# A change to a kernel

A Trainium2 kernel in raw Bass. Each change is traced through the code before it is run; then its result is given, and at the end why.

## The inputs

From the reference program:

~~~python
kernel_name = 'mk_xattn_ffn_d2_seqx_r4_5add20'
~~~

The reference program's inputs, by name, type and shape:

~~~text
x: float32 [4, 512, 256]
ctx_1024: float32 [4, 512, 256]
L0_xattn_W_diff: float32 [256, 256]
L0_xattn_b_diff: float32 [256]
L0_xattn_ln_g: float32 [256]
L0_xattn_ln_b: float32 [256]
L0_xattn_W1: float32 [1024, 256]
L0_xattn_b1: float32 [1024]
L0_xattn_W2: float32 [256, 1024]
L0_xattn_b2: float32 [256]
L0_ffn_W_in: float32 [256, 256]
L0_ffn_b_in: float32 [256]
L0_ffn_W_gate: float32 [256, 8]
L0_ffn_b_gate: float32 [8]
L0_ffn_W1: float32 [8, 256, 1024]
L0_ffn_b1: float32 [8, 1024]
L0_ffn_W2: float32 [8, 1024, 256]
L0_ffn_b2: float32 [8, 256]
L0_ffn_W_out: float32 [256, 256]
L0_ffn_b_out: float32 [256]
L1_xattn_Wq: float32 [256, 256]
L1_xattn_bq: float32 [256]
L1_xattn_Wk: float32 [256, 256]
L1_xattn_bk: float32 [256]
L1_xattn_Wv: float32 [256, 256]
L1_xattn_bv: float32 [256]
L1_xattn_Wo: float32 [256, 256]
L1_xattn_bo: float32 [256]
L1_ffn_w_red: float32 [256, 16]
L1_ffn_wg: float32 [8, 16]
L1_ffn_W1: float32 [8, 256, 512]
L1_ffn_b1: float32 [8, 512]
L1_ffn_W2: float32 [8, 512, 256]
L1_ffn_b2: float32 [8, 256]
~~~

## The kernel

This version passes the check below. Parts that the changes do not touch are left out, as marked.

~~~python
import numpy as np
import concourse.bass as bass
from concourse import mybir
from contextlib import ExitStack
from itertools import islice
F32 = mybir.dt.float32
F32R = mybir.dt.float32r
F16 = mybir.dt.float16
I32 = mybir.dt.int32
U32 = mybir.dt.uint32
ALU = mybir.AluOpType
ACT = mybir.ActivationFunctionType
AX = mybir.AxisListType
NB, TB, P, D = 4, 4, 128, 256
NT = NB * TB
S = 512
E = 8
TOK = 128
N0 = (2 * NT * P + E * (TOK - 1)) // TOK
N1 = (NT * P + E * (TOK - 1)) // TOK
H0, H1 = 1024, 512
NH, HD = 16, 16
WS = 64.0
K = 1024
# ... lines 25 to 31 left out
    def wait_ge(self, sem, value):
        if value > self.seen.get(sem.name, 0):
            self.eng.wait_ge(sem, value)
            self.seen[sem.name] = value
class Steps:
    def __init__(self, sem):
        self.sem, self.n, self.last = sem, {}, None
    def up(self, name):
        self.n[name] = self.n.get(name, 0) + 1
        self.last = (self.sem(name), self.n[name])
        return self.sem(name), 1
# ... lines 43 to 45 left out
        self.mm, self.ev, self.before = (full, use), (out, use), (out, use - 1)
# ... lines 47 to 60 left out
def weave(*gens):
    gens = [g for g in gens if g is not None]
    while gens:
        for g in list(gens):
            if next(g, gens) is gens:
# ... lines 66 to 84 left out
class Zone:
    def __init__(self, nc, start, length):
        self.nc, self.start, self.end, self.at = nc, start, start + length, start
    def __call__(self, name, *shape, dt=F32):
        t = self.nc.alloc_sbuf_tensor_at(name, list(shape), dt, offset=self.at)
        n = 2 if dt == F16 else 4
        for s in shape[1:]:
            n *= s
        self.at += n + (-n) % 32
        assert self.at <= self.end, (name, shape, self.at - self.end)
        return t
def build(nc, a, out):
    ctx = ExitStack()
    with ctx:
        sems = {}
        def sem(name):
            if name not in sems:
                sems[name] = ctx.enter_context(nc.semaphore("s_" + name))
            return sems[name]
        b0 = nc.sbuf_base + (-nc.sbuf_base) % 64
        PZ = Zone(nc, b0, 40 * K)
        WA = Zone(nc, PZ.end, 20 * K)
        SZ = Zone(nc, WA.end, 19 * K)
        MZ = Zone(nc, SZ.end, 128 * K)
        assert MZ.end <= nc.sbuf_usable_end
# ... lines 110 to 113 left out
        bgate = PZ("bgate", 128, E)
# ... lines 115 to 118 left out
        Wg = PZ("Wg", 128, 2, E)
# ... lines 120 to 123 left out
        pp, b1m = PZ("pp", 128, 16), PZ("b1m", 128, 64)
        U, ones = PZ("U", 128, 128), PZ("ones", 128, 128)
        io8, ioj = PZ("io8", 128, E), PZ("ioj", 128, 32)
# ... lines 127 to 131 left out
        tei0 = [PZ(f"tei0_{i}", 1, N0) for i in range(3)]
# ... lines 133 to 135 left out
        LNZ = Zone(nc, SZ.start + 16 * K, 3 * K)
# ... lines 137 to 141 left out
        tv, trash = TZ("tv", 128, 2, NT), TZ("trash", 128, N0)
        prow, qrow, qmask = TZ("prow", 128, 8), TZ("qrow", 128, 4), TZ("qmask", 128, 2, E)
        gi0, di0, gi1, di1 = (TZ(n, 128, k) for n, k in (("gi0", N0), ("di0", N0), ("gi1", N1), ("di1", N1)))
        TQ, TC, LQ, LC = (MZ(n, 128, 4, D) for n in ("TQ", "TC", "LQ", "LC"))
        DT = [MZ(f"DT{i}", 128, 2, S) for i in range(2)]
        LT = [MZ(f"LT{i}", 128, 2, S) for i in range(2)]
        ET = [MZ(f"ET{i}", 128, 4, S) for i in range(2)]
        CT = [MZ(f"CT{i}", 128, 4, D + 1) for i in range(2)]
        UB = [MZ(f"UB{i}", 128, D) for i in range(2)]
        UT = [MZ(f"UT{i}", 128, 2, 128) for i in range(2)]
        UZ = MZ("UZ", 128, 4, D)
        XB = MZ("XB", 128, 4, D)
        stage = [MZ.at + 4 * K, MZ.at + 8 * K, MZ.at + 12 * K]
        Q = [MZ(f"Q{i}", 128, 4, D) for i in range(3)]
        HT = [MZ(f"HT{i}", 128, 2, 2, S, dt=F16) for i in range(2)]
        gt_at = MZ.at
        G32 = [MZ(f"G32_{i}", 128, S) for i in range(2)]
        GT = [MZ(f"GT{i}", 128, 2, S, dt=F16) for i in range(8)]
        FZ = Zone(nc, MZ.at, MZ.end - MZ.at)
        gz = Zone(nc, gt_at, 40 * K)
        KVC = [gz(f"KVC{i}", 128, 2, S) for i in range(2)]
        KHL = [gz(f"KHL{i}", 128, 2, S, dt=F32R) for i in range(2)]
        VAB = gz("VAB", 128, 4, NH, 32)
        SR0 = [gz(f"SR0_{i}", 128, CH) for i in range(3)]
        SR = [FZ(f"SR{i}", 128, CH) for i in range(4)]
        SRS = [nc.alloc_sbuf_tensor_at(f"SRs{i}", [128, CH], F32, offset=o) for i, o in enumerate(stage)]
        lgz, top, idxu = FZ("lgz", 128, NT, E), FZ("top", 128, NT, 8), FZ("idxu", 128, NT, 8)
        lnm = [stats(FZ, f"m{i}", 4) for i in range(2)]
        XZ = Zone(nc, SZ.start, 16 * K)
        XN = XZ("XN", 128, 4, D)
        XTH = XZ("XTH", 128, 4, D)
        HL = XZ("HL", 128, 4, 2 * D, dt=F16)
        b2m0 = nc.alloc_sbuf_tensor_at("b2m0", [128, E * D], F32, offset=WA.start)
        SRW = [nc.alloc_sbuf_tensor_at(f"SRW{i}", [128, CH], F32, offset=WA.start + 4 * i * K) for i in range(3)]
        class Experts:
            def __init__(self, L, starts, hc, n, func, b1, b2, te, rings):
                self.L, self.hc, self.n, self.func, self.b1, self.b2, self.te = L, hc, n, func, b1, b2, te
# ... lines 179 to 187 stand in the diff
                self.ob = [rings(f"ob{L}_{i}", 128, D) for i in range(3)]
                self.m32 = [rings(f"m32_{L}_{i}", 128, 4, TOK) for i in range(2)]
                self.mh = [rings(f"mh{L}_{i}", 128, 4, TOK, dt=F16) for i in range(k)]
                self.ml = [rings(f"ml{L}_{i}", 128, 4, TOK, dt=F16) for i in range(k)]
                self.rows = nc.dram_tensor(f"rows{L}", (NT * P, 2 * D), F16, kind="Internal").ap()
                self.outs = nc.dram_tensor(f"outs{L}", (2 * NT * P + n * TOK, D), F32, kind="Internal").ap()
        class Split2:
            def __init__(self, *zones):
                self.zones = zones
            def __call__(self, name, *shape, dt=F32):
                n = 2 if dt == F16 else 4
                for s in shape[1:]:
# ... lines 200 to 206 stand in the diff
                self.L, self.ns, self.n, self.te, self.gi, self.di = L, ns, n, te, gi, di
                self.idxf = small(f"idxf{L}", 128, ns, 4)
                self.O, self.tmp = small(f"O{L}", 128, ns, 4, E), small(f"tmp{L}", 128, ns, 4, E)
                self.M, self.Mc, self.ms = small(f"M{L}", 128, 4, E, dt=F16), small(f"Mc{L}", 128, E, dt=F16), small(f"ms{L}", 128, E)
                self.rank, self.ri, self.kk, self.rl = (small(f"{x}{L}", 128, ns, 4) for x in ("rank", "ri", "kk", "rl"))
                self.rf, self.qf = small(f"rf{L}", 128, ns, 4), small(f"qf{L}", 128, ns, 4)
                self.cnt, self.tiles, self.be, self.b2 = (small(f"cnt{L}", 128, E), small(f"tiles{L}", 128, E), small(f"be{L}", 128, 2, E),
                                                          small(f"b2_{L}", 128, 2))
                self.sel, self.le, self.V = small(f"sel{L}", 128, n, dt=F16), small(f"le{L}", 128, n, dt=F16), small(f"V{L}", 128, 128, dt=F16)
                self.a1, self.a2, self.a3 = (small(f"a{i}_{L}", 128, n) for i in range(3))
                self.Q, self.R = big(f"Qh{L}", 128, ns * 4, 128, dt=F16), big(f"Rh{L}", 128, ns * 4, 128, dt=F16)
        R0 = Routing(0, 2, N0, FZ, XZ, tei0, gi0, di0)
        GB = [nc.alloc_sbuf_tensor_at(f"GB{b}", [128, 4, 2, D], F32, offset=MZ.start + (32 + 8 * b if b < 2 else 96 + 8 * b) * K) for b in range(NB)]
        cz = Split2(Zone(nc, WA.start, 18 * K), Zone(nc, SZ.start, 16 * K))
        MO = [cz(f"MO{i}", 128, 4, D) for i in range(2)]
        MT = [cz(f"MT{i}", 128, 2, S) for i in range(2)]
        AT = Zone(nc, MZ.start, 128 * K)
# ... lines 224 to 226 left out
        EZ = Split2(Zone(nc, WA.start, 18 * K), Zone(nc, SZ.start, 16 * K))
        EX = [EZ(f"EX{i}", 128, 2, S) for i in range(8)]
        LZ = Zone(nc, bin_off, K)
        ln3 = [stats(LZ, "a0", 4), stats(LZ, "a1", 12)]
        shift = [LZ("shift0", 128, 4), LZ("shift1", 128, 12)]
        MT_off, QHL_off, CX_off = WA.start + 18 * K, AT.at, AT.at + 4 * K
# ... lines 233 to 237 left out
        last_zone = AT.at
        MTR = nc.alloc_sbuf_tensor_at("MTR", [128, S], F32R, offset=MT_off)
        AZ = Zone(nc, SZ.start + 16 * K, 3 * K)
# ... lines 241 to 243 left out
        kd = nc.dram_tensor("kd", (NB, 2, 128, 2, S), F32, kind="Internal").ap()
        qd = nc.dram_tensor("qd", (NB, 2, 128, 2, S), F32, kind="Internal").ap()
        md = nc.dram_tensor("md", (NB, NH, S), F32, kind="Internal").ap()
        vd = nc.dram_tensor("vd", (NB, 128, 4, NH, 32), F32, kind="Internal").ap()
        BZ = Zone(nc, bc_off, 5 * K)
        b1m1, wgT, wgt = BZ("b1m1", 128, 32), BZ("wgT", 16, E), BZ("wgt", E, 64)
        lgz1, top1, idxu1 = BZ("lgz1", 128, NT, E), BZ("top1", 128, NT, 8), BZ("idxu1", 128, NT, 8)
        scr = BZ("scr", 128, NT)
        tei1 = [BZ(f"tei1_{i}", 1, N1) for i in range(3)]
        exz = BZ("exz", 128, NT, E)
        lng1 = [stats(BZ, f"g{i}", 4) for i in range(2)]
        HZ1 = Zone(nc, MZ.start + 16 * K, 16 * K)
        HL1 = HZ1("HL1", 128, 4, 2 * D, dt=F16)
        R1 = Routing(1, 1, N1, HZ1, HZ1, tei1, gi1, di1)
        VA_off = MZ.start + 80 * K
        SR1 = [nc.alloc_sbuf_tensor_at(f"SR1_{i}", [128, CH], F32, offset=VA_off + 4 * K * i) for i in range(2)]
        SR2 = [nc.alloc_sbuf_tensor_at(f"SR2_{i}", [128, CH], F32, offset=VA_off + 4 * K * i) for i in range(4)]
        XT1 = nc.alloc_sbuf_tensor_at("XT1", [128, 2, S], F32, offset=QHL_off)
# ... lines 262 to 268 stand in the diff
        bank_ap |= {"p0": PB[0][:, :], "p2": PB[1][:, :]}
        xv = a["x"].rearrange("b (t p) d -> b p t d", p=128)
        cv = a["ctx_1024"].rearrange("b (t p) d -> b p t d", p=128)
        ov = out.rearrange("b (t p) d -> p (b t) d", p=128)
        ring_of, uses = {}, {}
        for name, ids, total in (
                ("T", [0, 1], 14 * NB), ("S", [2, 3, 4], 14 * NB), ("Y", [5, 6, 7], 23 * NB + 3),
                ("eX0", [0, 1], N0), ("eU0", [2, 3, 4], 2 * N0), ("eD0", [5, 6, 7], N0), ("cT", [4, 5], 2 * NB), ("cY", [6, 7], 4 * NB),
                ("M", ["p0", "p2"], (32 + 2 + 4 + 3 + 6) * NB + 7 * (NB - 1) + 1), ("S2", [4, 5, 6], 64 * NB), ("o", [7], 4 * NB), ("R", [4, 5, 6, 7], 7 + 2),
                ("eX1", [0, 1], N1), ("eU1", [2, 3, 4], N1), ("eD1", [5, 6, 7], N1)):
            ring_of[name] = ids, [uses.get(BANK[i], 0) for i in ids], total
            for k, i in enumerate(ids):
                uses[BANK[i]] = uses.get(BANK[i], 0) + (total + len(ids) - 1 - k) // len(ids)
        def ring(name):
            return Ring(bank_ap, sem, *ring_of[name])
# ... lines 284 to 293 stand in the diff
                      m=(blocks(E0.w1h, E0.w1l, a["w1m0"]), SR + SRS, turn(8, 4) + [4, 5, 6, 0, 1, 2, 3, 4]),
                      p=(blocks(E0.w2h, E0.w2l, a["w2m0"]), SRW + SR[1:], [0, 1, 2, 3, 4, 5, 0, 1, 2, 4, 5, 0, 1, 2, 0, 1]),
                      n=(blocks(E1.w1h, E1.w1l, a["w1m1"]), SR1, turn(8, 2)), o=(blocks(E1.w2h, E1.w2l, a["w2m1"]), SR2, turn(8, 4)))
        chunk_dma, chunk_at, slot_of, loaded_chunks, split_chunks = {}, {}, {}, {}, 0
        for tag in "ampno":
            chunks, _, turns = splits[tag]
            chunk_at[tag] = split_chunks
            for i in range(len(chunks)):
                slot = slot_of[tag, i] = ("p" if tag == "p" else "w") + str(turns[i])
                loaded_chunks[slot] = loaded_chunks.get(slot, 0) + 16
                chunk_dma[tag, i] = (sem("d_" + slot), loaded_chunks[slot])
            split_chunks += len(chunks)
        def hi_token(tag, i):
            return sem("w_hi"), chunk_at[tag] + i + 1
        def lo_token(tag, i=-1):
            return sem("w_lo"), chunk_at[tag] + (i if i >= 0 else len(splits[tag][0]) - 1) + 1
        def tile_dma(what, L, j):
            k = 4 if what == "x" else 3
            return sem(f"d_e{what}{j % k}"), 16 * (j // k + 1 + (0, (N0 + k - 1 - j % k) // k)[L])
# ... lines 313 to 325 left out
        def order(p):
# ... lines 327 to 351 left out
            ex = p["experts"](E0)
# ... lines 353 to 391 left out
            ex = p["experts"](E1)
# ... lines 393 to 396 left out
        def sync_program(sync):
# ... lines 398 to 400 left out
            def load(name, o, i):
                n[name] = n.get(name, 0) + 16
                return sync.dma_start(o, i).then_inc(sem("d_" + name), 16)
# ... lines 404 to 421 left out
            def loads2():
# ... lines 423 to 430 left out
                load("wb", b1m[:, :], a["b1m0"])
# ... lines 432 to 434 left out
                load(f"c{b % 2}", CT[b % 2][:, :, 0:D], cv[b])
                yield from pause(16)
            def kv(b):
                yield from pause(6)
                if b + 2 < NB:
                    kv_load(b + 2)
            def split(tag):
                chunks, ring, turns = splits[tag]
                def fetch(i):
                    if tag == "m" and i == 8:
                        w.wait_ge(sem("h_lo"), NB)
                        w.wait_ge(sem("x1"), NB - 1)
                    if tag == "p" and i == 3:
                        w.wait_ge(*lo_token("m"))
                    if turns[i] in turns[:i]:
# ... lines 450 to 456 stand in the diff
                if tag == "p":
                    w.wait_ge(sem("x1"), NB)
                if tag == "n":
                    w.wait_ge(bO.banks[0][2], bO.base[0] + 4 * (NB - 1))
                if tag == "o":
                    w.wait_ge(bO.banks[0][2], bO.base[0] + 4 * NB)
                for i in range(ahead):
                    fetch(i)
                yield
                for i in range(len(chunks)):
                    yield
                    if i + ahead < len(chunks):
                        fetch(i + ahead)
                    yield
            def experts(M):
                yield
                if M.L == 0:
                    w.wait_ge(*lo_token("p"))
                    load("b2", b2m0[:, :], a["L0_ffn_b2"].rearrange("e d -> (e d)").partition_broadcast(128))
            def combine(b):
                all_out(w, E0)
                for s in range(2):
                    r0 = (s * NT + 4 * b) * P
                    load(f"g{b}", GB[b][:, :, s, :], E0.outs[r0:r0 + S].rearrange("(t p) d -> p t d", p=128))
# ... lines 481 to 491 left out
            def load_half(b, half):
# ... lines 493 to 498 left out
                sv = kd[b].rearrange("q (j r b) c n -> j q r (b c) n", j=2, r=16)
                for j in range(2):
                    for g, x in enumerate((0, 1, 0)):
                        r0 = 64 * j + 16 * g
                        load(f"ks{b % 2}{half}", KS[b % 2][r0:r0 + 16, sl, :].bitcast(F32), sv[j, x][:, sl])
# ... lines 504 to 517 left out
            def maxima(b, ahead=None):
                for half in range(2):
                    for t in range(4):
                        if ahead is not None and (half, t) == (1, 3):
# ... lines 522 to 533 left out
            def attend_loads():
                w.wait_ge(sem("xo"), NB)
                load("we", b1m1[:, :], a["b1m1"])
# ... lines 537 to 566 left out
            def attend_done():
                w.wait_ge(*lo_token("n"))
                w.wait_ge(bO.banks[0][2], bO.base[0] + 4 * NB)
                load("b2", b2m1[:, :], a["L1_ffn_b2"].rearrange("e d -> (e d)").partition_broadcast(128))
            def finish():
                all_out(w, E1)
                for b in range(NB):
                    load(f"g{b}", GB1[b][:, :, :], E1.outs[b * S:b * S + S].rearrange("(t p) d -> p t d", p=128))
# ... lines 575 to 583 left out
        def tensor_program(pe):
# ... lines 585 to 588 left out
            def transpose4(r, tiles):
                k = r.take()
                w.wait_ge(*k.before)
                for i, t in enumerate(tiles):
                    ins = pe.transpose(k.ap[0:t.shape[1], i * 128:(i + 1) * 128], t, ident[:, :])
# ... lines 594 to 649 left out
            def mlp(b):
                w.wait_ge(sem("h_hi"), b + 1)
                w.wait_ge(sem("h_lo"), b + 1)
                w.wait_ge(*lo_token("a", 1))
                for hc in range(8):
# ... lines 655 to 657 left out
                    for n, (wt, i, c) in enumerate(seq):
                        off = c * H0 + hc * 128
                        ins = pe.matmul(k.ap, wt[:, off:off + 128], HT[b % 2][:, i, c, :], start=n == 0, stop=n == 5)
                    ins.then_inc(k.full, 1)
                    yield
                w.wait_ge(*lo_token("a"))
                for t in range(4):
                    k = Y.take()
                    w.wait_ge(*k.before)
                    for hc in range(8):
                        w.wait_ge(sem("g_lo"), 8 * b + hc + 1)
                        for n, (i, x) in enumerate(((0, 0), (0, 1), (1, 0))):
                            ins = pe.matmul(k.ap[:, 0:D], GT[hc][:, i, t * 128:(t + 1) * 128], W2x[x][:, hc * D:(hc + 1) * D],
                                            start=hc == 0 and n == 0, stop=hc == 7 and n == 2)
# ... lines 672 to 674 left out
            def project(r, src, wi, c):
                k = r.take()
                w.wait_ge(*k.before)
                for kk in range(2):
                    ins = pe.matmul(k.ap[:, 0:S], Wqkv[:, wi, kk, c * 128:(c + 1) * 128], src[:, kk, :], start=kk == 0, stop=kk == 1)
# ... lines 680 to 693 left out
            def moe_pre(b):
# ... lines 695 to 717 left out
                for t in range(4):
                    for c in range(2):
                        ins = pe.matmul(k.ap[:, t * E:(t + 1) * E], xt[:, c, t * 128:(t + 1) * 128], Wg[:, c, :], start=c == 0, stop=c == 1)
# ... lines 721 to 734 left out
            def ranks(r, b, y):
# ... lines 736 to 739 left out
                for t in range(4):
                    c = slice(t * E, (t + 1) * E)
# ... lines 742 to 745 left out
                for t in range(4):
                    pe.matmul(k.ap[:, 4 * E:5 * E], oh[:, :], r.M[:, t, :], start=t == 0, stop=False)
                pe.matmul(k.ap[:, 4 * E:5 * E], oh[:, :], r.Mc[:, :], start=False, stop=True).then_inc(k.full, 1)
# ... lines 749 to 757 left out
            def route(r):
                if r is R1:
                    for x in (S2, o):
                        x.rest(w)
                y = Y if r is R0 else R
# ... lines 763 to 770 left out
            def experts(M):
                L, hc_n = M.L, M.hc
# ... lines 773 to 775 left out
                def load(j):
                    k = eX.take()
                    w.wait_ge(*k.before)
                    w.wait_ge(sem("idh"), 1)
                    w.wait_ge(*tile_dma("x", L, j))
                    kh = k.ap.bitcast(F16).rearrange("p (c n) -> p c n", c=8)
                    for c in range(4):
                        ins = pe.transpose(kh[:, c, :], M.xr[j % 4][:, c * 128:(c + 1) * 128], identh[:, :])
                    ins.then_inc(k.full, 1)
                    return k
                def up(j):
                    if j == 0:
                        w.wait_ge(*lo_token("mn"[L]))
                    w.wait_ge(*kx[j].ev)
                    for hc in range(hc_n):
                        if hc % 4 == 0:
                            k = eU.take()
                            w.wait_ge(*k.before)
                        hi, lo = M.w1h[hc::hc_n], M.w1l[hc::hc_n]
                        seq = [(hi[0], 0), (hi[1], 1), (hi[0], 2), (hi[1], 3), (lo[0], 0), (lo[1], 1)]
                        h4 = hc % 4
                        for i, (wt, xc) in enumerate(seq):
                            ins = pe.matmul(k.ap[:, h4 * TOK:(h4 + 1) * TOK], wt[:, bass.ds(regs[j], 128)], M.xt[j % 2][:, xc, :],
                                            start=i == 0, stop=i == 5)
                        if h4 == 3:
                            ins.then_inc(k.full, 1)
                        yield
                def down(j):
                    if j == 0:
                        w.wait_ge(*lo_token("po"[L]))
                    k = eD.take()
                    w.wait_ge(*k.before)
                    for hc in range(hc_n):
# ... lines 809 to 817 stand in the diff
                kx = {j: load(j) for j in range(2)}
                w.wait_ge(*te_at[L])
                regs = [pe.value_load(M.te[0][0:1, j:j + 1].bitcast(I32), min_val=0, max_val=(E - 1) * 128) for j in range(M.n)]
                yield
                lag = LAG[L]
                for j in range(M.n + lag):
                    ups = up(j) if j < M.n else nothing()
                    downs = down(j - lag) if j >= lag else nothing()
                    next(ups, None)
                    weave(ups, downs)
                    if j + 2 < M.n:
                        kx[j + 2] = load(j + 2)
                if L == 0:
                    for x in (eX, eU, eD):
                        x.rest(w)
            def combine(b):
# ... lines 834 to 941 left out
            def wg_norm():
# ... lines 943 to 945 left out
                pe.transpose(k.ap[0:16, 0:E], wgt[:, 32:48], ident[0:E, 0:E]).then_inc(k.full, 1)
            def gate(b):
# ... lines 948 to 963 left out
                for t in range(4):
                    ins = pe.matmul(k.ap[:, t * E:(t + 1) * E], XR1[:, t * 128:(t + 1) * 128], wgT[:, :], start=True, stop=True)
# ... lines 966 to 976 left out
        def scalar_program(act):
# ... lines 978 to 982 left out
            def read_out(r, dst, f=ACT.Copy, view=lambda x: x, **kw):
# ... lines 984 to 986 left out
            def pre(b):
# ... lines 988 to 1000 left out
                for src, dst, o in ((TQ, LQ, 0), (TC, LC, 4)):
                    for t in range(4):
                        ins = act.activation(dst[:, t, :], src[:, t, :], ACT.Ln, scale=rr8[i][:, 8 + o + t:9 + o + t],
# ... lines 1004 to 1012 left out
            def s_exp(b):
                for mc in range(4):
                    read_out(Sx, ET[b % 2][:, mc, :], ACT.Exp, scale=-1.0 / 16)
# ... lines 1016 to 1028 left out
            def mlp(b):
                if b == 0:
# ... lines 1031 to 1033 left out
                    w.wait_ge(*lo_token("a"))
                for hc in range(8):
                    w.wait_ge(sem("g_lo"), max(8 * b + hc - 1, 0))
                    read_out(Sx, G32[hc % 2][:, :], ACT.Gelu, bias=pp[:, 4 + hc:5 + hc], scale=1.0 / WS)
# ... lines 1038 to 1045 left out
                    k = Sx.take()
                    w.wait_ge(*k.mm)
                    w.wait_ge(sem(f"d_kw{c}"), 16 * b)
                    act.activation(KHL[c][:, 0, :], k.ap, ACT.Identity, bias=pp[:, 14 + c:15 + c]).then_inc(sem("k_hi"), 1)
                    yield
                for t in range(4):
                    Y.take()
                    yield
            def split(tag):
                chunks, bufs, turns = splits[tag]
                yield
                if tag == "p":
                    w.wait_ge(sem("x1"), NB)
                    w.wait_ge(*lo_token("m"))
                for i, (_, hi, _) in enumerate(chunks):
                    if tag == "m" and i == 8:
# ... lines 1062 to 1068 stand in the diff
                yield from pause(MP)
                xt = XTH[:, :, :].rearrange("p a n -> p (a n)").rearrange("p (c n) -> p c n", c=2)
                for c in range(2):
                    read_out(T, xt[:, c, :])
                yield from pause(2)
                for t in range(4):
                    kh = Y.take()
                    if t % 2:
                        yield
                w.wait_ge(*kh.ev)
                w.wait_ge(sem("d_hl0"), 16 * b)
                act.activation(HL[:, :, 0:D], XN[:, :, :], ACT.Copy).then_inc(sem("x_hi0"), 1)
                for c in range(2):
                    read_out(T, xt[:, c, :])
                yield from pause(2)
# ... lines 1084 to 1092 left out
            def route(r):
                te_at[r.L] = (Y if r is R0 else R).take().ev
                (Y if r is R0 else R).skip(1)
                if r is R0:
# ... lines 1097 to 1101 left out
            def experts(M):
                L, hc_n = M.L, M.hc
# ... lines 1104 to 1107 left out
                for j in range(M.n):
                    reg = act.value_load(M.te[1][0:1, j:j + 1].bitcast(I32), min_val=0, max_val=(E - 1) * hc_n)
                    for g in range(hc_n // 4):
                        x = j * (hc_n // 4) + g
# ... lines 1112 to 1114 left out
                        for h4 in range(4):
                            ins = act.activation(M.m32[x % 2][:, h4, :], k.ap[:, h4 * TOK:(h4 + 1) * TOK], M.func,
                                                 bias=M.b1[:, bass.ds(reg + 4 * g + h4, 1)], scale=1.0 / WS)
# ... lines 1118 to 1121 left out
            def combine(b):
                yield
                for t in range(4):
# ... lines 1125 to 1127 left out
                    act.activation(MO[b % 2][:, t, :], GB[b][:, t, 0, :], ACT.Copy, scale=ww[:, 0, tt:tt + 1]).then_inc(sem("mo_a"), 1)
# ... lines 1129 to 1134 left out
            def qprep(b):
# ... lines 1136 to 1139 left out
                for t in range(4):
                    ins = act.activation(XQ[:, t, :], X[:, 4 * b + t, :], ACT.Identity, scale=nt[:, at + t:at + t + 1], bias=sh[:, at + t:at + t + 1])
# ... lines 1142 to 1160 left out
            def attend(b, tails):
                for n in range(32):
# ... lines 1163 to 1165 left out
                    for i in range(2):
                        k = S2.take()
                        w.wait_ge(*k.mm)
                        act.activation(EX[m % len(EX)][:, i, :], k.ap, ACT.Exp, scale=0.25).then_inc(k.out, 1)
# ... lines 1170 to 1192 left out
            def gate(b):
# ... lines 1194 to 1202 left out
                act.activation(HL1[:, :, 0:D], XQ[:, :, :], ACT.Copy).then_inc(sem("x_hi1"), 1)
                yield
                w.wait_ge(*k.mm)
                act.activation(XR1[:, :], k.ap[0:16, 0:S], ACT.Copy).then_inc(k.out, 1)
# ... lines 1207 to 1217 left out
        def vector_program(v):
# ... lines 1219 to 1264 left out
            def pre(b):
# ... lines 1266 to 1268 left out
                for t in range(4):
                    ins = v.tensor_scalar(q[:, t, :], X[:, 4 * b + t, :], *sc[t], ALU.subtract, ALU.mult)
# ... lines 1271 to 1284 left out
                for src, o in ((TQ, 0), (TC, 4)):
                    for t in range(4):
                        ins = v.tensor_scalar(src[:, t, :], src[:, t, :], r[:, 8 + o + t:9 + o + t], r[:, 16 + o + t:17 + o + t], ALU.mult, ALU.add)
                ins.then_inc(*c.up("v"))
                w.wait_ge(*c.last)
                v.tensor_tensor(TQ[:, :, :], TQ[:, :, :], TC[:, :, :], ALU.subtract).then_inc(*c.up("dif"))
# ... lines 1291 to 1298 left out
            def rest(b):
# ... lines 1300 to 1319 left out
                for t in range(4):
                    ins = v.tensor_scalar(z[:, t, :], q[:, t, :], *sc[t], ALU.subtract, ALU.mult)
# ... lines 1322 to 1330 left out
                hi = HT[b % 2][:, 0, :, :].rearrange("p c (t n) -> p c t n", t=4)
                for cc in range(2):
                    ins = v.tensor_copy(hi[:, cc], zc[:, cc])
                ins.then_inc(*c.up("h_hi"))
                yield
            def mlp(b):
# ... lines 1337 to 1341 left out
                for hc in range(8):
                    k = Sx.take()
                    w.wait_ge(*k.ev)
                    v.tensor_copy(GT[hc][:, 0, :], G32[hc % 2][:, :]).then_inc(*c.up("g_hi"))
# ... lines 1346 to 1348 left out
                for t in range(4):
                    k = Y.take()
                    w.wait_ge(*k.mm)
                    v.scalar_tensor_tensor(out=q[:, t, :], in0=k.ap[:, 0:D], scalar=1.0 / WS, in1=q[:, t, :], op0=ALU.mult, op1=ALU.add).then_inc(k.out, 1)
# ... lines 1353 to 1355 left out
                for t in range(4):
                    ins = v.scalar_tensor_tensor(out=XB[:, t, :], in0=q[:, t, :], scalar=sc[t][0], in1=lng, op0=ALU.subtract, op1=ALU.mult)
# ... lines 1358 to 1364 left out
            def kv(b):
                for cc in range(2):
                    k = Sx.take()
                    w.wait_ge(sem("k_hi"), 2 * b + cc + 1)
                    w.wait_ge(sem(f"d_kw{cc}"), 16 * b)
                    v.scalar_tensor_tensor(out=KHL[cc][:, 1, :], in0=k.ap, scalar=pp[:, 14 + cc:15 + cc], in1=KHL[cc][:, 0, :].bitcast(F32),
                                           op0=ALU.add, op1=ALU.subtract).then_inc(k.out, 1)
                    yield
                for t in range(4):
                    k = Y.take()
                    w.wait_ge(*k.mm)
                    w.wait_ge(sem("d_vw"), 16 * b)
                    v.tensor_tensor(VAB[:, t, :, 0:16], k.ap[:, 0:D].rearrange("p (h d) -> p h d", d=16), bv.rearrange("p (h d) -> p h d", d=16),
                                    ALU.add).then_inc(k.out, 1)
                    yield
            def split(tag):
                chunks, bufs, turns = splits[tag]
                yield
                for i, (_, hi, lo) in enumerate(chunks):
                    yield
# ... lines 1385 to 1391 stand in the diff
                w.wait_ge(sem("x_lo0"), b)
                for t in range(4):
                    ins = v.tensor_scalar(XN[:, t, :], X[:, 4 * b + t, :], *sc[t], ALU.subtract, ALU.mult)
                ins.then_inc(*c.up("xn"))
                yield from pause(MP)
                T.skip(2)
                yield from pause(2)
                w.wait_ge(sem("d_wb"), 9 * 16)
                for t in range(4):
                    k = Y.take()
                    w.wait_ge(*k.mm)
                    v.tensor_tensor(XN[:, t, :], k.ap[:, 0:D], bin_[:, :], ALU.add).then_inc(k.out, 1)
                    if t % 2:
                        yield
                T.skip(2)
                yield from pause(2)
                k = Y.take()
                w.wait_ge(*k.mm)
                v.tensor_tensor(lgz[:, 4 * b:4 * b + 4, :], k.ap[:, 0:4 * E].rearrange("p (t e) -> p t e", e=E),
                                bgate[:, :].unsqueeze(1).to_broadcast([128, 4, E]), ALU.add).then_inc(k.out, 1)
# ... lines 1412 to 1427 left out
            def tables():
                k = Y.take()
                pi, sh, lo = (prow[:, i:i + 1] for i in range(3))
# ... lines 1431 to 1442 left out
                v.tensor_single_scalar(lo.bitcast(I32), pi.bitcast(I32), 15, ALU.bitwise_and)
                v.tensor_scalar(tv[:, 0, :], ioj[:, 0:NT], 128.0, p1, ALU.mult, ALU.add)
                v.tensor_scalar(trash[:, :], iotah[:, 0:N0], 128.0, pt, ALU.mult, ALU.add).then_inc(*c.up("v"))
# ... lines 1446 to 1448 left out
                v.tensor_copy(qk, lo.bitcast(I32)).then_inc(*c.up("v"))
# ... lines 1450 to 1453 left out
            def onehot(r, idx):
# ... lines 1455 to 1459 left out
                for s in range(ns):
                    ins = v.tensor_tensor(r.O[:, s], io8[:, :].unsqueeze(1).to_broadcast([128, 4, E]),
                                          r.idxf[:, s, :].unsqueeze(2).to_broadcast([128, 4, E]), ALU.is_equal)
# ... lines 1463 to 1468 left out
            def place(r, b, y):
                k, ns, last = y.take(), r.ns, b == NB - 1
                ranks = k.ap[:, 0:4 * E].rearrange("p (t e) -> p t e", e=E)
# ... lines 1472 to 1497 left out
                if last:
                    v.tensor_scalar(r.cnt[:, :].bitcast(I32), k.ap[:, 4 * E:5 * E], 127.0, None, ALU.add, ALU.bypass).then_inc(k.out, 1)
# ... lines 1500 to 1504 left out
                    v.tensor_tensor(r.be[:, :, :], qmask[:, :, :], r.cnt[:, :].unsqueeze(1).to_broadcast([128, 2, E]), ALU.mult).then_inc(*c.up("v"))
# ... lines 1506 to 1509 left out
                    v.tensor_scalar(r.sel[:, :], iotah[:, 0:r.n], r.b2[:, 0:1], qrow[:, 1:2], ALU.subtract, ALU.is_equal).then_inc(*c.up(f"sel{r.L}"))
# ... lines 1511 to 1523 left out
            def route(r):
# ... lines 1525 to 1534 left out
                v.tensor_scalar(r.gi[:, :].bitcast(U32), r.a1[:, :], 1.0, 0.0, ALU.subtract, ALU.max).then_inc(*c.up(f"gi{L}"))
                w.wait_ge(*k1.mm)
                hc = E0.hc if L == 0 else E1.hc
                for i, f in enumerate((128, hc, D)):
                    ins = v.tensor_scalar(r.te[i][:, :].bitcast(I32), k1.ap[0:1, 0:r.n], float(E - 1), float(f), ALU.min, ALU.mult)
# ... lines 1540 to 1547 left out
                if L == 0:
                    v.tensor_tensor(d01[:, :], top[:, :, 1], top[:, :, 0], ALU.subtract).then_inc(*c.up("d01"))
# ... lines 1550 to 1555 left out
                else:
                    v.tensor_tensor(exz[:, :, :], lgz1[:, :, :], top1[:, :, 0:1].to_broadcast([128, NT, E]), ALU.subtract).then_inc(*c.up("exz"))
# ... lines 1558 to 1561 left out
            def experts(M):
                L, hc_n = M.L, M.hc
                eX, eU, eD = ring(f"eX{L}"), ring(f"eU{L}"), ring(f"eD{L}")
                w.wait_ge(*c.last)
                def load(j):
                    k = eX.take()
                    w.wait_ge(*k.mm)
                    v.tensor_copy(M.xt[j % 2][:, :, :], k.ap.bitcast(F16)[:, 0:4 * TOK].rearrange("p (c n) -> p c n", c=4)).then_inc(k.out, 1)
                def up(j, gs):
                    for g in gs:
                        x = j * (hc_n // 4) + g
                        k = eU.take()
                        m, h, l = M.m32[x % 2], M.mh[x % len(M.mh)], M.ml[x % len(M.ml)]
                        w.wait_ge(*k.ev)
                        v.tensor_copy(h[:, :, :], m[:, :, :]).then_inc(*c.up("v"))
                        w.wait_ge(*c.last)
                        v.tensor_tensor(l[:, :, :], m[:, :, :], h[:, :, :], ALU.subtract).then_inc(*c.up(f"mid{L}"))
                def down(j):
                    if j == 0:
                        w.wait_ge(sem("d_b2"), 16 * (L + 1))
                    reg = v.value_load(M.te[2][0:1, j:j + 1].bitcast(I32), min_val=0, max_val=(E - 1) * D)
                    k = eD.take()
                    w.wait_ge(*k.mm)
# ... lines 1585 to 1590 stand in the diff
                yield
                w.wait_ge(*c.last)
                lag, gs = LAG[L], range(hc_n // 4)
                for j in range(M.n + lag):
                    if j < M.n:
                        up(j, gs[:-1])
                    if j + 2 < M.n:
                        load(j + 2)
                    if j >= lag:
                        down(j - lag)
                    if j < M.n:
                        up(j, gs[-1:])
            def combine_begin():
                all_out(w, E0)
                v.memset(MTR[64:65, :].bitcast(F32), 1.0).then_inc(*c.up("rows"))
            def combine(b):
# ... lines 1607 to 1631 left out
            def qprep(b):
# ... lines 1633 to 1636 left out
                for cc in range(2):
# ... lines 1638 to 1640 left out
                    v.scalar_tensor_tensor(out=QHL[cc][:, 1, :], in0=k.ap[:, 0:S], scalar=pp[:, 12 + cc:13 + cc], in1=QHL[cc][:, 0, :].bitcast(F32),
                                           op0=ALU.add, op1=ALU.subtract).then_inc(k.out, 1)
# ... lines 1643 to 1693 left out
            def wg_norm():
# ... lines 1695 to 1699 left out
                rsqrt(wgt[:, 16:17], 1, wgt[:, 20:24], parts=E)
# ... lines 1701 to 1710 left out
                v.tensor_copy(wgT[:, :], k.ap[0:16, 0:E]).then_inc(k.out, 1)
            def gate(b):
# ... lines 1713 to 1715 left out
                for t in range(4):
                    ins = v.tensor_scalar(XQ[:, t, :], X[:, 4 * b + t, :], *sc[t], ALU.subtract, ALU.mult)
# ... lines 1718 to 1728 left out
                v.tensor_copy(lgz1[:, 4 * b:4 * b + 4, :], k.ap[:, 0:4 * E].rearrange("p (t e) -> p t e", e=E)).then_inc(k.out, 1)
# ... lines 1730 to 1755 left out
        def pool_program(pool):
            w = Waits(pool)
            Sx, Y = ring("S"), ring("Y")
            def pre(b):
                yield from pause(9)
                w.wait_ge(sem("ln"), b + 1)
                pool.tensor_tensor(LQ[:, :, :], LQ[:, :, :], LC[:, :, :], ALU.subtract).then_inc(sem("lgr"), 1)
# ... lines 1763 to 1773 left out
            def rest(b):
# ... lines 1775 to 1786 left out
                hi, lo = (HT[b % 2][:, i, :, :].rearrange("p c (t n) -> p c t n", t=4) for i in range(2))
                for c in range(2):
                    ins = pool.tensor_tensor(lo[:, c], zc[:, c], hi[:, c], ALU.subtract)
                ins.then_inc(sem("h_lo"), 1)
                yield
            def mlp(b):
                for hc in range(8):
                    Sx.take()
                    w.wait_ge(sem("g_hi"), 8 * b + hc + 1)
                    pool.tensor_tensor(GT[hc][:, 1, :], G32[hc % 2][:, :], GT[hc][:, 0, :], ALU.subtract).then_inc(sem("g_lo"), 1)
# ... lines 1797 to 1813 left out
            def moe_pre(b):
# ... lines 1815 to 1819 left out
                pool.tensor_tensor(HL[:, :, D:2 * D], XN[:, :, :], HL[:, :, 0:D], ALU.subtract).then_inc(sem("x_lo0"), 1)
                w.wait_ge(sem("x_lo0"), b + 1)
                pool.dma_start(E0.rows[b * S:b * S + S].rearrange("(t p) d -> p t d", p=128), HL[:, :, :]).then_inc(sem("d_hl0"), 16)
# ... lines 1823 to 1830 left out
            def experts(M):
                L, r = M.L, (R0, R1)[M.L]
                eX, eD = ring(f"eX{L}"), ring(f"eD{L}")
                def fetch(j):
                    if j >= 4:
                        w.wait_ge(*eX.take().mm)
                    pool.indirect_dma_start(out=M.xr[j % 4][:, :], out_offset=None, in_=M.rows,
                                            in_offset=bass.IndirectOffsetOnAxis(ap=r.gi[:, j:j + 1].bitcast(U32), axis=0)
                                            ).then_inc(tile_dma("x", L, j)[0], 16)
                def store(j):
                    w.wait_ge(*eD.take().ev)
                    pool.indirect_dma_start(out=M.outs, out_offset=bass.IndirectOffsetOnAxis(ap=r.di[:, j:j + 1].bitcast(U32), axis=0),
                                            in_=M.ob[j % 3][:, :], in_offset=None).then_inc(tile_dma("o", L, j)[0], 16)
# ... lines 1844 to 1859 left out
            def qprep(b):
# ... lines 1861 to 1870 left out
                sv = qd[b].rearrange("q (j r b) c n -> j q r (b c) n", j=2, r=16)
                for j in range(2):
                    for g, x in enumerate((0, 0, 1)):
                        r0 = 64 * j + 16 * g
                        pool.dma_start(QS[b % 3][r0:r0 + 16, :, :].bitcast(F32), sv[j, x]).then_inc(sem(f"d_qs{b % 2}"), 16)
# ... lines 1876 to 1878 left out
            def gate(b):
                yield from pause(3 * GAP)
                w.wait_ge(sem("x_hi1"), b + 1)
                pool.tensor_tensor(HL1[:, :, D:2 * D], XQ[:, :, :], HL1[:, :, 0:D], ALU.subtract).then_inc(sem("x_lo1"), 1)
                w.wait_ge(sem("x_lo1"), b + 1)
                pool.dma_start(E1.rows[b * S:b * S + S].rearrange("(t p) d -> p t d", p=128), HL1[:, :, :]).then_inc(sem("d_hl1"), 16)
                yield from pause(4 * GAP + 2)
            order(dict(start=nop, kv_load=nop, loads1=nop, loads2=nop, pre=pre, s_exp=s_exp, rest=rest, mlp=mlp, kv=kv, split=skip_split,
                       moe_pre=moe_pre, tables=Y.take, route=lambda r: Y.skip(2) if r is R0 else None, experts=experts,
# ... lines 1888 to 1896 left out
def layouts(v):
    f = np.float32
    c = np.ascontiguousarray
    def kmaj(w, k):
        return c(w.reshape(k, 128, w.shape[-1]).transpose(1, 0, 2))
    def heads(w):
        return w.reshape(-1, 4, 2, 2, 16).transpose(0, 2, 3, 4, 1).reshape(w.shape)
# ... lines 1904 to 1934 left out
    d["b1m1"] = c(v["L1_ffn_b1"].reshape(32, 128).T)
    d["b1m0"] = c(v["L0_ffn_b1"].reshape(64, 128).T)
    return d
def kernel(**inputs):
# ... lines 1939 to 1942 left out
    aps = {n: nc.dram_tensor("in_" + n, x.shape, mybir.dt.from_np(x.dtype), kind="ExternalInput").ap()
# ... lines 1944 to 1948 left out
~~~

## The check

Each version is built for the chip and then run in the instruction-level simulator with its race detector on. The run must end, and the outputs must be finite and agree with the reference within bounds. A version can fail by a data race, a semaphore race, a deadlock, NaN or inf, wrong values, a read of memory that it has not written, or a refusal by the build. The simulator fills memory that was never written with NaN and refuses most reads of bytes that still belong to an earlier tile.

## Change 1, to the kernel above

~~~diff
--- before.py
+++ after.py
@@ -179,9 +179,11 @@
                 n1, n2 = E * 128, E * D
                 def blocks(name, n, os):
                     return [nc.alloc_sbuf_tensor_at(f"{name}{L}_{i}", [128, n], F16, offset=o) for i, o in enumerate(os)]
-                self.w1h, self.w1l, self.w2h, self.w2l = (
+                self.w1h, self.w1l, self.w2 = (
                     blocks(name, n, [o + 2 * n * i for o in os for i in range(k)])
-                    for name, n, os, k in zip(("w1h", "w1l", "w2h", "w2l"), (n1, n1, n2, n2), starts, (hc, hc, hc // 2, hc // 2)))
+                    for name, n, os, k in zip(("w1h", "w1l", "w2_"), (n1, n1, 2 * n2), starts, (hc, hc, hc // 2)))
+                w2 = [t[:, :].rearrange("p (e x n) -> p e x n", x=2, n=D) for t in self.w2]
+                self.w2h, self.w2l = ([t[:, :, i, :] for t in w2] for i in range(2))
                 k = hc // 4 * 2 + 1
                 self.xr = [rings(f"xr{L}_{i}", 128, 2 * D, dt=F16) for i in range(4)]
                 self.xt = [rings(f"xt{L}_{i}", 128, 4, TOK, dt=F16) for i in range(2)]
@@ -200,7 +202,7 @@
                     n *= s
                 z = next(z for z in self.zones if z.at + n + (-n) % 32 <= z.end)
                 return z(name, *shape, dt=dt)
-        E0 = Experts(0, [[MZ.start + (o + d) * K for d in (0, s)] for o, s in ((0, 32), (16, 32), (64, 16), (96, 16))], 8, N0, ACT.Relu, b1m, b2m0, tei0, Split2(
+        E0 = Experts(0, [[MZ.start + (o + d) * K for d in (0, s)] for o, s in ((0, 32), (16, 32), (64, 32))], 8, N0, ACT.Relu, b1m, b2m0, tei0, Split2(
             Zone(nc, WA.start + 12 * K, 8 * K), Zone(nc, SZ.start, 16 * K)))
         class Routing:
             def __init__(self, L, ns, n, small, big, te, gi, di):
@@ -262,7 +264,7 @@
         XR1 = nc.alloc_sbuf_tensor_at("XR1", [16, S], F32, offset=MT_off)
         EZ1 = Split2(Zone(nc, WA.start, 18 * K), Zone(nc, SZ.start, 16 * K))
         b2m1 = EZ1("b2m1", 128, E * D)
-        E1 = Experts(1, [[o, o + 8 * K] for o in (MZ.start + 32 * K, MZ.start + 48 * K, MZ.start + 64 * K, last_zone)], 4, N1, ACT.Gelu, b1m1, b2m1, tei1, EZ1)
+        E1 = Experts(1, [[o, o + 8 * K] for o in (MZ.start + 32 * K, MZ.start + 48 * K)] + [[MZ.start + 64 * K, last_zone]], 4, N1, ACT.Gelu, b1m1, b2m1, tei1, EZ1)
         GB1 = [nc.alloc_sbuf_tensor_at(f"GB1_{i}", [128, 4, D], F32, offset=MZ.start + 4 * i * K) for i in range(NB)]
         PB = [ctx.enter_context(nc.psum_tensor(f"pb{i}", [128, 1024], F32)) for i in range(4)]
         bank_ap = {i: PB[i // 2][:, i % 2 * 512:i % 2 * 512 + 512] for i in range(8)}
@@ -284,10 +286,15 @@
         def cut(hi, lo, src):
             return [(src[:, c:c + CH], hi[:, c:c + CH], lo[:, c:c + CH]) for c in range(0, hi.shape[1], CH)]
         def blocks(hi, lo, src):
-            n, k = hi[0].shape[1] // E, len(hi)
+            k = len(hi)
+            n = src.shape[1] // (E * k)
             m = CH // n
             sv = src.rearrange("p (e c n) -> p e c n", c=k, n=n)
-            return [(sv[:, e0:e0 + m, c, :], hi[c][:, e0 * n:(e0 + m) * n], lo[c][:, e0 * n:(e0 + m) * n]) for c in range(k) for e0 in range(0, E, m)]
+            if len(hi[0].shape) == 2:
+                hi, lo = ([t[:, :].rearrange("p (e n) -> p e n", n=n) for t in x] for x in (hi, lo))
+            return [(sv[:, e0:e0 + m, c, :], hi[c][:, e0:e0 + m, :], lo[c][:, e0:e0 + m, :]) for c in range(k) for e0 in range(0, E, m)]
+        def shaped(buf, like):
+            return buf if len(like.shape) == 2 else buf.rearrange("p (e n) -> p e n", e=like.shape[1])
         def turn(n, k):
             return [i % k for i in range(n)]
         splits = dict(a=(cut(*W1x, a["W1T"].rearrange("p c n -> p (c n)")) + cut(*W2x, a["W2T"].rearrange("p c n -> p (c n)")), SR0, turn(4, 3)),
@@ -450,7 +457,7 @@
                         w.wait_ge(*lo_token(tag, i - 1 - turns[i - 1::-1].index(turns[i])))
                     src = chunks[i][0]
                     buf = ring[turns[i]][:, :]
-                    load(slot_of[tag, i], buf if tag == "a" else buf.rearrange("p (e n) -> p e n", e=src.shape[1]), src)
+                    load(slot_of[tag, i], shaped(buf, src), src)
                 ahead = {"m": 4, "p": 6}.get(tag, len(ring))
                 if tag == "m":
                     w.wait_ge(sem("x1"), 1)
@@ -809,9 +816,8 @@
                         x = j * (hc_n // 4) + hc // 4
                         w.wait_ge(sem(f"mid{L}"), x + 1)
                         h, l = M.mh[x % len(M.mh)][:, hc % 4, :], M.ml[x % len(M.ml)][:, hc % 4, :]
-                        for src, wt in ((h, M.w2h[hc]), (l, M.w2h[hc]), (h, M.w2l[hc])):
-                            ins = pe.matmul(k.ap[:, 0:D], src, wt[:, bass.ds(regs[j] * 2, D)], start=hc == 0 and wt is M.w2h[0] and src is h,
-                                            stop=hc == hc_n - 1 and wt is M.w2l[hc])
+                        pe.matmul(k.ap, h, M.w2[hc][:, bass.ds(regs[j] * 4, 2 * D)], start=hc == 0, stop=False)
+                        ins = pe.matmul(k.ap[:, 0:D], l, M.w2[hc][:, bass.ds(regs[j] * 4, D)], start=False, stop=hc == hc_n - 1)
                         if hc == hc_n - 1:
                             ins.then_inc(k.full, 1)
                         yield
@@ -1062,7 +1068,7 @@
                         w.wait_ge(sem("z"), NB)
                         w.wait_ge(sem("h_lo"), NB)
                     w.wait_ge(*chunk_dma[tag, i])
-                    act.activation(hi, bufs[turns[i]][:, :], ACT.Copy, scale=WS).then_inc(sem("w_hi"), 1)
+                    act.activation(hi, shaped(bufs[turns[i]][:, :], hi), ACT.Copy, scale=WS).then_inc(sem("w_hi"), 1)
                     yield
                     yield
             def moe_pre(b):
@@ -1385,7 +1391,7 @@
                     if tag == "p" and i >= 6:
                         w.wait_ge(*c.last)
                     w.wait_ge(*hi_token(tag, i))
-                    v.scalar_tensor_tensor(out=lo, in0=bufs[turns[i]][:, :], scalar=WS, in1=hi, op0=ALU.mult, op1=ALU.subtract).then_inc(*c.up("w_lo"))
+                    v.scalar_tensor_tensor(out=lo, in0=shaped(bufs[turns[i]][:, :], hi), scalar=WS, in1=hi, op0=ALU.mult, op1=ALU.subtract).then_inc(*c.up("w_lo"))
                     yield
             def moe_pre(b):
                 sc = ln_stats([X[:, 4 * b + t, :] for t in range(4)], lnm[b % 2], [(sem("x1"), b + 1)] * 4)
@@ -1585,6 +1591,9 @@
                     if j >= 3:
                         w.wait_ge(*tile_dma("o", L, j - 3))
                     v.scalar_tensor_tensor(out=M.ob[j % 3][:, :], in0=k.ap[:, 0:D], scalar=1.0 / WS, in1=M.b2[:, bass.ds(reg, D)],
+                                           op0=ALU.mult, op1=ALU.add).then_inc(*c.up("v"))
+                    w.wait_ge(*c.last)
+                    v.scalar_tensor_tensor(out=M.ob[j % 3][:, :], in0=k.ap[:, D:2 * D], scalar=1.0 / WS, in1=M.ob[j % 3][:, :],
                                            op0=ALU.mult, op1=ALU.add).then_inc(k.out, 1)
                 load(0)
                 load(1)
~~~

### Trace

1. Hunks in order.
 - Experts: `w2h`/`w2l` become views of `self.w2`, tiles of `2 * n2` fp16 with hi and lo interleaved per expert.
 - E0 starts: the third entry is MZ+64K and MZ+96K, the fourth goes. E1 starts: MZ+64K and `last_zone`.
 - `blocks`/`shaped`: 3-D views for chunks and staging.
 - Sync load, ACT `hi`, DVE `lo`: these use `shaped`.
 - PE `down`: one 512-column matmul and one 256-column matmul replace three.
 - DVE `down`: a second `scalar_tensor_tensor` adds columns D:2D of the bank.

2. Sizes. For L0, n2 = 8*256 = 2048, so a `w2` tile is 4096 fp16 = 8 KiB. With k = 4 per start, the tiles cover MZ+64K..96K and 96K..128K. w1h keeps 0..16K and 32..48K, w1l keeps 16..32K and 48..64K. The zip has three members and three starts. For L1, k = 2: 64..80K and 16 KiB from `last_zone`, the same bytes as before. No growth.

3. Is the weight index right? `regs[j]` is e*128, so `regs[j] * 4` is e*512, the start of expert e in "(e x n)". A 2*D slice gives hi then lo, and a D slice gives hi. For e = 7 the slice ends at 3584+512 = 4096. Indices are in bounds.

4. Is the accumulation right? At hc=0 the matmul `k.ap` has start=True over the full 512 columns, exactly one bank. The next adds l*hi to columns 0:256 with start=False. Middle trips (hc=3, say) add h*hi and l*hi to the left half, and h*lo to the right. At the last hc, stop is on the left-half matmul only. The right half never gets a stop flag; the Trainium skill says `last_mm` behaves as 0x0. The increment is on the last matmul, and matmuls complete in order. The values agree with the old three products.

5. The DVE pair: each instruction has one PSUM input and one SBUF tensor. The first writes `M.ob` and increments through `c.up("v")`; `w.wait_ge(*c.last)` precedes the read in the second. `k.out` moves to the second, so the store and bank reuse wait for both reads. This closes the same-engine read-after-write.

6. Shapes in `blocks`. For w1 L0, k=16 and src is 16384 wide, so n=128, m=8 with CH=1024 (4 KiB staging spacing). For w2 L0, k=8, n=256, m=4, two chunks per hc, 16 chunks. `shaped` views staging as "(e n)" with e=4; source, hi and lo all are [128,4,256]. For tag "a" everything stays 2-D. Shapes agree.

7. The addresses written by each chunk have changed. Old: hi chunk i at MZ+64K+2K*i, by ACT, never above 96K; lo at MZ+96K+2K*i, by DVE. New: both lie in MZ+64K+4K*i for 4 KiB, in alternating 512-byte runs. So ACT now writes up to MZ+128K. What else lives there during "p"? Its staging is `SRW + SR[1:]`, and SR is in FZ.

8. FZ start, in bytes from MZ: TQ..LC 16384; DT, LT 16384; ET 16384, total 49152. CT: 4*257*4 = 4112, padded 4128, twice: 57408. UB and UT 4096: 61504. UZ, XB 8192: 69696. Q 12288: 81984. HT 8192: 90176. G32 4096: 94272. GT 16384: 110656. Thus SR[1] = 114752..118848, SR[2] = 118848..122944, SR[3] = 122944..127040.

9. Turns for "p": 0,1,2,3,4,5,0,1,2,4,5,0,1,2,0,1. Ring index 3 is SR[1] (chunk 3), index 4 is SR[2] (chunks 4 and 9), index 5 is SR[3] (chunks 5 and 10). New chunk targets:
 - chunk 12: 65536+49152 = 114688..118784, over SR[1];
 - chunk 13: 118784..122880, over SR[2];
 - chunk 14: 122880..126976, over SR[3];
 - chunk 15: 126976..131072, over lgz, top, idxu and more of FZ.

10. Does anything order ACT's hi 13 after DVE's lo 9, which reads SR[2] as `in0`? ACT waits in the printed "p" path are `x1`, `lo_token("m")`, then only `chunk_dma[tag, i]`. The load of chunk 13 waits `lo_token(tag, i - 1 - turns[i - 1::-1].index(turns[i]))`: turns[12::-1] is 1,0,5,4,2, index of 2 is 4, giving chunk 8. Earlier fetches wait for less: chunk 12 for lo 7, chunk 11 for lo 6, chunk 10 for lo 5. So hi 13 is ordered after lo 8 only. ACT can run hi 9..13 while DVE still has lo 9 ahead of it. The first hi run of chunk 13, 118784..119296, overlaps SR[2] from 118848. This is a write against an unordered read.

11. Same question for the neighbours. Chunk 12 against chunk 3's reads: the load of 12 waits lo 7, closed. Chunk 14 against chunk 10's reads: turns[13::-1] is 2,1,0, so it waits lo 11, closed. Chunk 14's first 64 bytes touch the SR[2] tail, also closed by lo 11. In the old layout the writer above 96K was DVE, whose lo 13 follows lo 9 on its own queue with `w.wait_ge(*c.last)` for i >= 6; the ACT writer has no counterpart.

12. Chunk 15's hi over routing data in FZ: its load waits lo 12. Whether routing precedes that lies in left-out lines of `order`; not judged. For L1, "o" staging is MZ+80K..96K, apart from 64..80K; every load waits `bO` at 4*NB. `last_zone`'s address is left out.

13. Weighing: indices, sums and sync of the new matmul pair hold. The fault is ACT's chunk 13 hi write onto staging SR[2] while DVE's lo 9 read has no printed order against it. Left-out interleaving could add an incidental wait, but the printed chain gives lo 8 only. If the read lost in time, values would also go wrong, but the race detector meets the pair first. The forecast is a data race.

Verdict before the run: it fails with a data race (chance of passing: 10 in 100).

### Result

The version failed with a data race.

~~~text
RaceCondition: Single-core race (core 0)
WRITE(w2_0_6_223) without proper synchronization with prior op READ(SR2_162) which is DVE instruction #854, but this WRITE is only synchronized with DVE instructions through #853.
Prior Instruction I-7506 : DVE TensorScalarPtr wait:S[s_w_hi]>=30 out=[dt.float16@w2_0_4_221_set+2304:[[4096, 128], [512, 4], [1, 256]]] in=[dt.float32@SR2_162_set:[[1024, 128], [1, 1024]], 64, dt.float16@w2_0_4_221_set+2048:[[4096, 128], [512, 4], [1, 256]]] op0=AluOpType.mult reverse0=False op1=AluOpType.subtract reverse1=False apply_transpose=False is_tensor_scalar_addr=False is_scalar_tensor_tensor=True is_tensor_tensor_scan=False negate_second_output=False  update:S[s_w_lo]++1
Current Instruction I-1831 : ACT Activation wait:S[s_d_p2]>=48 out=[dt.float16@w2_0_6_223_set+2048:[[4096, 128], [512, 4], [1, 256]]] in=[dt.float32@SRW2_184_set:[[1024, 128], [1, 1024]], 0, 64, 0] func=ActivationFunctionType.Copy  update:S[s_w_hi]++1
~~~

## Trying a fix

Step 10 found it: the write to `w2_0_6` at +2048 is hi 13, DVE #854 reads `SR2_162` for lo 9, and `s_d_p2` >= 48 orders only through lo 8, #853. ACT must wait for earlier lo chunks, chunk 15 over routing data included.

~~~diff
--- before.py
+++ after.py
@@ -1069,4 +1069,6 @@
                         w.wait_ge(sem("h_lo"), NB)
                     w.wait_ge(*chunk_dma[tag, i])
+                    if tag == "p" and i > 12:
+                        w.wait_ge(*lo_token(tag, i - 1))
                     act.activation(hi, shaped(bufs[turns[i]][:, :], hi), ACT.Copy, scale=WS).then_inc(sem("w_hi"), 1)
                     yield
~~~

Hi 13 now follows lo 12, hence lo 9. Hi 15 follows lo 14, whose old destination covered `top`, so DVE's routing reads likely precede it. Lo `i - 1` needs only hi `i - 1`, and its step comes before hi `i`, so no cycle is seen. The risks are left-out users of the bytes under chunk 15, ACT's new writes at `last_zone`, and the right half's missing stop flag. A pass is likelier than not. Chance of passing: 73 in 100.

The patched version passed the check.

The run confirms that the race is gone; the patched version was not run on a chip. Hi 13 needs lo 9 and gets lo 12, so some overlap of ACT with DVE on chunks 13 to 15 is given up. Hi 14's load already waits for lo 11, which covers the staging reads of lo 9 and lo 10, so its new wait for lo 13 is more than the printed lines ask for. The waits for hi 14 and 15 were not tested alone; chunk 15's rests on left-out routing lines. "Lo `i - 1` needs only hi `i - 1`" is false: from chunk 6 on, "p" also waits `*c.last`.

## Why change 1 failed

The rule is in the Trainium skill's big-picture page: engines run independently, and unsynced access to the same memory is a real hazard. In the kernel before the change, DVE both read `SR[2]` in lo 9 and overwrote it, in lo 10 to 12, on its own queue with `w.wait_ge(*c.last)`. On a chip, staging could be overwritten before lo 9 reads it (not run).

The trace in hindsight. Step 10 decided it, using the layout of steps 8 and 9, and holds. Step 11 rightly has lo 13 follow lo 9, but this is not the order that mattered: the old lo 13 wrote inside `SR[3]`, and `SR[2]` was covered by lo 10, 11 and 12.

Step 9 leaves out that chunk 15 also covers the last 64 bytes of `SR[3]` (126976 to 127040). Its load waits for lo 12, so that is ordered after lo 10.

Step 12 left chunk 15 against the routing data to unseen lines of `order`, and L1 to the unseen address of `last_zone`. The patched version keeps both layouts and passes. For chunk 15 it also adds a wait for lo 14, so its run does not show whether that wait was needed. The matmul pair and the two DVE adds of steps 4 and 5 also stand in it.

To carry over. When a layout change moves part of a buffer from one engine's writes to another's, recompute which bytes each write now covers and what orders the new writer after the other engines' earlier reads and writes of them. The old writer's queue order does not carry over to the new one.
